# A change to a kernel

A Trainium2 kernel in raw Bass. Each change is traced through the code before it is run; then its result is given, and at the end why.

## The kernel

This version passes the check below. Parts that the changes do not touch are left out, as marked.

~~~python
from contextlib import ExitStack
import concourse.bass as bass
from concourse import mybir
F32 = mybir.dt.float32
F16 = mybir.dt.float16
BF16 = mybir.dt.bfloat16
I32 = mybir.dt.int32
U32 = mybir.dt.uint32
ALU = mybir.AluOpType
ACT = mybir.ActivationFunctionType
AX = mybir.AxisListType
P = 128
LN_EPS = 1e-5
NORM_EPS = 1e-12
def gps_layer(nc, x, src, dst, w_qkv, b_qkv, w_lr, b_r, w_proj, b_proj, temp,
              w1, b1, wg, bg, wd, bd, rows_sorted, out):
    N, C = x.shape
    TP = 125
    T = N // TP
    KC = C // P
    NCH = src.shape[1]
    GC = 10
    NG = NCH // GC
    OHW = TP * (T - 1) + P
    H = temp.shape[1]
    D = C // H
    HG = P // D
    SC2 = float(D) ** 0.5
    SC = SC2 ** 0.5
    HID = w1.shape[2]
    KH = HID // P
    E = bg.shape[1]
    HALF = [(0, (N + 1) // 2), ((N + 1) // 2, N)]
    HW = HALF[0][1]
    BANK = 512
    SPLIT = [(0, BANK), (BANK, N)]
    assert N == T * TP and NG * GC == NCH and NG % 2 == 0 and H == 2 * HG
    with ExitStack() as ctx:
        def sb(name, shape, dt=F32):
            return ctx.enter_context(nc.sbuf_tensor(name, shape, dt))
        def sem(name):
            return ctx.enter_context(nc.semaphore(name))
        ps = ctx.enter_context(nc.psum_tensor("ps", [P, 8, BANK], F32))
        psf = ps[:, :, :].rearrange("p b n -> p (b n)")
        x_sb = sb("x_sb", [TP, T, C])
        src_i = sb("src_i", [TP, NCH], I32)
        dst_i = sb("dst_i", [TP, NCH], I32)
        wqkv_sb = sb("wqkv_sb", [P, KC, 3 * C])
        bqkv_sb = sb("bqkv_sb", [1, 3 * C])
        wlr_sb = sb("wlr_sb", [P, KC, 2 * C])
        wproj_sb = sb("wproj_sb", [P, KC, C])
        br_sb = sb("br_sb", [TP, C])
        bproj_sb = sb("bproj_sb", [TP, C])
        temp_sb = sb("temp_sb", [TP, H])
        w1_sb = sb("w1_sb", [P, KC, HID])
# ... lines 56 to 58 left out
        WD = E * KH * C
        OH = 2 * 2 * GC * OHW // 2
        BIG = 2 * KH * N
        LATE = -(-(OH - BIG) // (KH * C))
# ... lines 63 to 66 left out
        ident = sb("ident", [P, P])
        blk = sb("blk", [P, P])
        identh = sb("identh", [P, P], F16)
        node_ids = sb("node_ids", [TP, OHW], F16)
        ids_m1 = sb("ids_m1", [TP, OHW], F16)
        ones_c = sb("ones_c", [P, P])
# ... lines 73 to 77 left out
        src_f = sb("src_f", [TP, NCH])
        dst_f = sb("dst_f", [TP, NCH])
# ... lines 80 to 84 left out
        at_sb = sb("at_sb", [P, T * N])
        qk_sb = sb("qk_sb", [P, 2560])
        oh = mem[0:TP, WD + BIG - OH:WD + BIG].bitcast(BF16).rearrange("p (b w j n) -> p b w j n", b=2, w=2, j=GC)
# ... lines 88 to 93 left out
        RW = rows_sorted.shape[1]
        row = sb("row", [TP, T, RW])
        x2 = row[:, :, 0:C]
        x2n = row[:, :, C:2 * C]
        selp = row[:, :, 2 * C:2 * C + E]
        node = row[:, :, 2 * C + E]
        bn = sb("bn", [TP, T, 6])
        mv = sb("mv", [TP, T, 2])
        rstd = sb("rstd", [TP, T])
        xn = x2n
        xnT = sb("xnT", [P, KC, N])
        xb = sb("xb", [TP, T, C])
        qk = qk_sb[0:TP, :].rearrange("p (t c) -> p t c", t=T)
        sq = at_sb[0:TP, 0:T * 2 * C].rearrange("p (t c) -> p t c", t=T)
# ... lines 108 to 111 left out
        MA = sb("MA", [P, 2, P])
        ks = sb("ks", [P, 2])
        vs = sb("vs", [P, 2])
        NGB = 4
        g = qk_sb[0:TP, 0:NGB * 2 * HW].rearrange("p (b i n) -> p b i n", b=NGB, i=2)
        yT = sb("yT", [P, 2, N])
        uq = yT
        AT = at_sb[0:TP, :].rearrange("p (s n) -> p s n", s=T)
        cnt = sb("cnt", [TP, T])
        x2nT = xnT
        lg = sb("lg", [TP, T, E])
        mx = sb("mx", [TP, T])
        ex = sb("ex", [TP, T, E])
        se = sb("se", [TP, T])
# ... lines 126 to 131 left out
        pos_f = sb("pos_f", [TP, T])
# ... lines 133 to 141 left out
        in_bqkv = sem("in_bqkv")
# ... lines 143 to 149 left out
        pool_const = sem("pool_const")
# ... lines 151 to 153 left out
        flag_sum = sem("flag_sum")
        flags_ready = sem("flags_ready")
        oh_ready = sem("oh_ready")
        steps_ready = sem("steps_ready")
        half_ready = sem("half_ready")
        st_ps = sem("st_ps")
        A_left = sem("A_left")
        st_copied_a = sem("st_copied_a")
        st_copied_v = sem("st_copied_v")
        hl_ready = sem("hl_ready")
        oh_free = sem("oh_free")
        var_ready = sem("var_ready")
        std_ready = sem("std_ready")
        xn_ready = sem("xn_ready")
        xT_ps = sem("xT_ps")
        xT_ready = sem("xT_ready")
        qkv_ps = sem("qkv_ps")
        qkv_copied = sem("qkv_copied")
# ... lines 172 to 189 left out
        rp_ps = sem("rp_ps")
        x2_ready = sem("x2_ready")
# ... lines 192 to 200 left out
        rows_back = sem("rows_back")
        esum_ps = sem("esum_ps")
        eflags_ready = sem("eflags_ready")
        selT_ps = sem("selT_ps")
# ... lines 205 to 209 left out
        AW = TP + 1
        def a_block(s, t):
            return ps[:, s, AW * t:AW * (t + 1)] if t < 4 else ps[:, 5 + s // 4, AW * (s % 4):AW * (s % 4 + 1)]
        def count_parts():
            for s in range(T):
                yield tiles(AT[:, s, 0:4 * TP]), ps[0:TP, s, 0:4 * AW].rearrange("p (t n) -> p t n", n=AW)
            yield AT[:, 0:4, 4 * TP:N], ps[0:TP, 5, 0:4 * AW].rearrange("p (t n) -> p t n", n=AW)
            yield AT[:, 4, 4 * TP:N], ps[0:TP, 6, 0:AW]
        ACT_STEPS = (5, 6)
        def wide(b):
            return psf[:, BANK * b:BANK * b + T * P].rearrange("p (t n) -> p t n", n=P)[:, :, 0:TP]
        def wide_h(b):
            return ps[:, b, :].bitcast(F16)[:, 0:T * P].rearrange("p (t n) -> p t n", n=P)[:, :, 0:TP]
        ST_BANKS = (6, 7, 4, 5)
        def tiles(row):
            return row.rearrange("p (t n) -> p t n", n=TP)
        units = [(hg, hf, m, pr) for hg in range(2) for hf in range(2) for m in range(T) for pr in range(2)]
        SLOTS = 3
        block = ctx.enter_context(nc.Block())
        @block.sync
        def _(sp):
            sp.dma_start(src_i[:, :], src).then_inc(in_e, 16)
            sp.dma_start(dst_i[:, :], dst).then_inc(in_e, 16)
            sp.dma_start(wqkv_sb[:, :, :], w_qkv).then_inc(in_wqkv, 16)
            sp.dma_start(bqkv_sb[:, :], b_qkv).then_inc(in_bqkv, 16)
            sp.dma_start(wlr_sb[:, :, :], w_lr).then_inc(in_wlr, 16)
            sp.dma_start(br_sb[:, :], b_r.partition_broadcast(TP)).then_inc(in_bias, 16)
            sp.dma_start(bproj_sb[:, :], b_proj.partition_broadcast(TP)).then_inc(in_bias, 16)
            sp.dma_start(temp_sb[:, :], temp.partition_broadcast(TP)).then_inc(in_bias, 16)
            sp.dma_start(wproj_sb[:, :, :], w_proj).then_inc(in_wproj, 16)
            sp.dma_start(w1_sb[:, :, :], w1).then_inc(in_w1, 16)
            sp.dma_start(b1_sb[:, :], b1).then_inc(in_gate, 16)
            sp.dma_start(wg_sb[:, :, :], wg).then_inc(in_gate, 16)
            sp.dma_start(bg_sb[:, :], bg.partition_broadcast(TP)).then_inc(in_gate, 16)
            sp.dma_start(bd_sb[:, :], bd).then_inc(in_bd, 16)
            for e in range(E):
                if e == E - LATE:
                    sp.wait_ge(A_done, 1)
                sp.dma_start(wd_sb[:, e, :, :], wd[:, e, :, :]).then_inc(in_wd, 16)
            sp.wait_ge(rows_sent, 16 * T)
            sp.dma_start(row[:, :, :], rows_sorted.rearrange("(t p) c -> p t c", p=TP)).then_inc(rows_back, 16)
        @block.gpsimd
        def _(pool):
            made = [0]
            def step(ins):
                made[0] += 1
                ins.then_inc(pool_chain, 1)
                pool.wait_ge(pool_chain, made[0])
# ... lines 258 to 269 left out
            step(nc.gpsimd.tensor_copy(identh[:, :], ident[:, :]))
            nc.gpsimd.memset(zeros[:, :], 0.0).then_inc(pool_const, 1)
            step(nc.gpsimd.iota(erank[:, :], pattern=[[-1, E]], base=E, channel_multiplier=0,
                                allow_small_or_imprecise_dtypes=True))
# ... lines 274 to 280 left out
            step(nc.gpsimd.affine_select(out=tri[:, :], in_=tri[:, :], compare_op=ALU.is_gt, fill=0.0,
                                         base=0, pattern=[[1, TP]], channel_multiplier=-1))
            nc.gpsimd.memset(z[:, :, C:C + 1], 1.0).then_inc(pool_const, 1)
            pool.wait_ge(in_x, 16)
            pool.wait_ge(in_bias, 48)
# ... lines 286 to 289 left out
            nc.gpsimd.iota(node, pattern=[[TP, T]], base=0, channel_multiplier=1,
                           allow_small_or_imprecise_dtypes=True).then_inc(pool_const, 1)
            for t in range(T):
                pool.wait_ge(scales_ready, 1)
# ... lines 294 to 301 left out
                ins.then_inc(hl_ready, 1)
            pool.wait_ge(pool_const, 3)
            pool.wait_ge(pos_ready, 1)
            for t in range(T):
                nc.gpsimd.indirect_dma_start(rows_sorted, bass.IndirectOffsetOnAxis(pos[:, t:t + 1], 0),
                                             row[:, t, :], None).then_inc(rows_sent, 16)
            for t in range(T):
                pool.wait_ge(acc_ready, T * E + t + 1)
                nc.gpsimd.indirect_dma_start(out, bass.IndirectOffsetOnAxis(node_u[:, t:t + 1], 0),
                                             x2[:, t, :], None).then_inc(out_sent, 16)
            pool.wait_ge(out_sent, 16 * T)
        @block.scalar
        def _(act):
            act.dma_start(x_sb[:, :, :], x.rearrange("(t p) c -> p t c", p=TP)).then_inc(in_x, 16)
            act.wait_ge(var_ready, 1)
            nc.scalar.activation(rstd[:, :], rstd[:, :], ACT.Sqrt).then_inc(std_ready, 1)
            for c in range(KC):
                act.wait_ge(xT_ps, c + 1)
                nc.scalar.copy(tiles(xnT[:, c, :]), wide(2 * c)).then_inc(xT_ready, 1)
            for t in range(T):
                act.wait_ge(qkv_ps, t + 1)
                nc.scalar.copy(qk[:, t, :], ps[0:TP, 6 + t % 2, :])
                nc.scalar.activation(sq[:, t, :], ps[0:TP, 6 + t % 2, :], ACT.Square)
                nc.scalar.copy(v[:, t, :], ps[0:TP, 4 + t % 2, 0:C])
                if t == 0:
                    act.wait_ge(pool_const, 2)
                nc.scalar.copy(z[:, t, 0:C], ps[0:TP, 4 + t % 2, C:2 * C]).then_inc(qkv_copied, 1)
            act.wait_ge(half_ready, 1)
            def steps(first, last):
                with act.Fori(first, last) as i:
                    for b in range(2):
                        act.wait_ge(oh_free, 2 * i + b + 1)
                        for j in range(ACT_STEPS[b]):
                            col = i * (2 * GC) + (b * GC + j)
                            ins = nc.scalar.activation(oh[:, b, 1, j, :], ids_m1[:, :], ACT.Sign,
                                                       bias=half_dst[:, bass.ds(col, 1)])
                        ins.then_inc(steps_ready, 1)
            steps(0, 1)
            act.wait_ge(norm_sq, 1)
            nc.scalar.activation(nrm[:, 0, :, :], nrm[:, 0, :, :], ACT.Sqrt, scale=SC2)
            nc.scalar.activation(nrm[:, 1, :, :], nrm[:, 1, :, :], ACT.Sqrt).then_inc(norm_sd, 1)
            steps(1, NG // 2)
            act.wait_ge(A_done, 1)
            for counts, sums in count_parts():
                nc.scalar.copy(counts, sums[..., 0:TP]).then_inc(A_left, 1)
            for c in range(2):
                act.wait_ge(qkT_ps, c + 1)
                nc.scalar.copy(tiles(qT[:, c, :]), wide(2 * c)).then_inc(qkT_copied, 1)
            for n in range(0, 2 * H, 2):
                act.wait_ge(st_ps, n + 1)
                nc.scalar.copy(tiles(st[:, n % 2, n // 2, :]), wide_h(ST_BANKS[n % 4])).then_inc(st_copied_a, 1)
            for u, (hg, hf, m, pr) in enumerate(units):
                lo, hi = HALF[hf]
                w = hi - lo
                act.wait_ge(s_ps, u + 1)
                if u >= NGB:
                    act.wait_ge(g_used, (u - NGB) // 2 + 1)
                b = 2 * (u % SLOTS)
                nc.scalar.activation(g[:, u % NGB, :, 0:w], ps[0:TP, b:b + 2, 0:w], ACT.Square,
                                     bias=sc2_col[0:TP, :]).then_inc(g_ready, 1)
            act.wait_ge(var_ready, 2)
            nc.scalar.activation(rstd[:, :], rstd[:, :], ACT.Sqrt).then_inc(std_ready, 1)
            for c in range(KC):
                act.wait_ge(xT_ps, KC + c + 1)
                nc.scalar.copy(tiles(x2nT[:, c, :]), wide(2 * c)).then_inc(xT_ready, 1)
            act.wait_ge(in_gate, 48)
            def hidden(again):
                for k in range(KH):
                    act.wait_ge(f_ps, again * KH + k + 1)
                    nc.scalar.activation(hT[:, k, :], psf[:, 1024 * (k % 2):1024 * (k % 2) + N], ACT.Gelu,
                                         bias=b1_sb[:, k:k + 1]).then_inc(h_ready, 1)
            hidden(0)
            act.wait_ge(ex_in, 1)
            nc.scalar.activation(ex[:, :, :], lg[:, :, :], ACT.Exp).then_inc(ex_ready, 1)
            for c in range(KC):
                act.wait_ge(xT_ps, 2 * KC + c + 1)
                nc.scalar.copy(tiles(x2nT[:, c, :]), wide(2 * c)).then_inc(xT_ready, 1)
            hidden(1)
        @block.vector
        def _(dve):
            made = [0]
            def step(ins):
                made[0] += 1
                ins.then_inc(dve_chain, 1)
                dve.wait_ge(dve_chain, made[0])
# ... lines 387 to 389 left out
            step(nc.vector.tensor_copy(dst_f[:, :], dst_i[:, :]))
            nc.vector.tensor_scalar(half_dst[:, :], dst_f[:, :], -1.0, 0.5, ALU.mult, ALU.add).then_inc(half_ready, 1)
            dve.wait_ge(pool_chain, 3)
            step(nc.vector.tensor_tensor(ge, dst_f[:, None, :].broadcast_to([TP, T + 1, NCH]),
                                         thr[:, :, None].broadcast_to([TP, T + 1, NCH]), ALU.is_ge))
            step(nc.vector.tensor_tensor(inr, ge[:, 0:T, :], ge[:, 1:T + 1, :], ALU.subtract))
            nc.vector.tensor_reduce(in_tile[:, :, :], inr.rearrange("p k (g j) -> p k g j", j=GC),
                                    AX.X, ALU.add).then_inc(flag_rows, 1)
            dve.wait_ge(in_x, 16)
            for t in range(T):
                step(nc.vector.bn_stats(bn[:, t, :], x_sb[:, t, :]))
                step(nc.vector.bn_aggr(mv[:, t, :], bn[:, t, :]))
            nc.vector.tensor_scalar(rstd[:, :], mv[:, :, 1], LN_EPS, None, ALU.add).then_inc(var_ready, 1)
            dve.wait_ge(flag_sum, 1)
            dve.wait_ge(pool_chain, 3 + T)
# ... lines 405 to 410 left out
            nc.vector.tensor_copy(flags[:, :], flag_g[:, :]).then_inc(flags_ready, 1)
            dve.wait_ge(std_ready, 1)
            step(nc.vector.reciprocal(rstd[:, :], rstd[:, :]))
            for t in range(T):
                ins = nc.vector.tensor_scalar(xn[:, t, :], x_sb[:, t, :], mv[:, t, 0:1], rstd[:, t:t + 1],
                                              ALU.subtract, ALU.mult)
            ins.then_inc(xn_ready, 1)
            def fill(first, last):
                with dve.Fori(first, last) as i:
                    for b in range(2):
                        dve.wait_ge(oh_free, 2 * i + b + 1)
                        for j in range(GC):
                            col = i * (2 * GC) + (b * GC + j)
                            ins = nc.vector.tensor_scalar(oh[:, b, 0, j, :], node_ids[:, :],
                                                          src_f[:, bass.ds(col, 1)], None, ALU.is_equal)
                            if j >= ACT_STEPS[b]:
                                ins = nc.vector.tensor_scalar(oh[:, b, 1, j, :], ids_m1[:, :],
                                                              dst_f[:, bass.ds(col, 1)], 2.0, ALU.is_ge, ALU.mult)
                        ins.then_inc(oh_ready, 1)
            fill(0, 1)
            dve.wait_ge(qkv_copied, T)
            for w in range(2):
                ins = nc.vector.tensor_reduce(
                    nrm[:, w, :, :], sq[:, :, w * C:(w + 1) * C].rearrange("p t (h d) -> p t h d", d=D),
                    AX.X, ALU.add)
            ins.then_inc(norm_sq, 1)
            fill(1, 2)
# ... lines 438 to 441 left out
            nc.vector.scalar_tensor_tensor(nrm[:, 0, :, :], nrm[:, 0, :, :], SC2,
                                           temp_sb[:, None, :].broadcast_to([TP, T, H]), ALU.mult, ALU.mult)
            nc.vector.tensor_scalar(nrm[:, 1, :, :], nrm[:, 1, :, :], SC, None, ALU.mult).then_inc(scales_ready, 1)
            fill(2, NG // 2)
            for n, (counts, sums) in enumerate(count_parts()):
                dve.wait_ge(A_left, n + 1)
                nc.vector.tensor_tensor(counts, sums[..., 1:AW], counts, ALU.subtract).then_inc(A_copied, 1)
            dve.wait_ge(m_ps, 1)
            for hg in range(2):
# ... lines 451 to 455 left out
            for n in range(1, 2 * H, 2):
                dve.wait_ge(st_ps, n + 1)
                nc.vector.tensor_copy(tiles(st[:, n % 2, n // 2, :]), wide_h(ST_BANKS[n % 4])).then_inc(st_copied_v, 1)
            for hg in range(2):
                dve.wait_ge(u_ps, hg + 1)
# ... lines 461 to 463 left out
            for hg in range(2):
                dve.wait_ge(n_ps, hg + 1)
                nc.vector.tensor_scalar(rn[:, hg, :], psf[:, 1024 * hg:1024 * hg + N],
                                        2.0 * N * SC2 * SC2, None, ALU.add).then_inc(n_ready, 1)
            dve.wait_ge(n_ready, 2)
            for hg in range(2):
                step(nc.vector.reciprocal(rn[:, hg, :], rn[:, hg, :]))
            for k in range(4):
                hg, (lo, hi) = k // 2, HALF[k % 2]
                dve.wait_ge(g_used, T * (k + 1))
                nc.vector.scalar_tensor_tensor(yT[:, hg, lo:hi], ps[:, 6 + k % 2, 0:hi - lo], vs[:, hg:hg + 1],
                                               rn[:, hg, lo:hi], ALU.add, ALU.mult).then_inc(y_ready, 1)
            dve.wait_ge(xb_ready, 1)
            for t in range(T):
                dve.wait_ge(rp_ps, t + 1)
                a = ps[0:TP, 2 * (t % 2), :]
                r = ps[0:TP, 2 * (t % 2) + 1, :]
                step(nc.vector.tensor_scalar(cnt[:, t:t + 1], a[:, C:C + 1], 2.0, None, ALU.max))
                step(nc.vector.reciprocal(cnt[:, t:t + 1], cnt[:, t:t + 1]))
                step(nc.vector.scalar_tensor_tensor(x2[:, t, :], a[:, 0:C], cnt[:, t:t + 1], xb[:, t, :],
                                                    ALU.mult, ALU.add))
                nc.vector.tensor_tensor(x2[:, t, :], x2[:, t, :], r[:, 0:C], ALU.add).then_inc(x2_ready, 1)
                dve.wait_ge(x2_ready, t + 1)
                step(nc.vector.bn_stats(bn[:, t, :], x2[:, t, :]))
                step(nc.vector.bn_aggr(mv[:, t, :], bn[:, t, :]))
            nc.vector.tensor_scalar(rstd[:, :], mv[:, :, 1], LN_EPS, None, ALU.add).then_inc(var_ready, 1)
            dve.wait_ge(std_ready, 2)
            step(nc.vector.reciprocal(rstd[:, :], rstd[:, :]))
            for t in range(T):
                ins = nc.vector.tensor_scalar(x2n[:, t, :], x2[:, t, :], mv[:, t, 0:1], rstd[:, t:t + 1],
                                              ALU.subtract, ALU.mult)
            ins.then_inc(xn_ready, 1)
            dve.wait_ge(lg_ps, 1)
            dve.wait_ge(in_gate, 48)
            step(nc.vector.tensor_tensor(lg[:, :, :], ps[0:TP, 4, 0:T * E].rearrange("p (t e) -> p t e", e=E),
                                         bg_sb[:, None, :].broadcast_to([TP, T, E]), ALU.add))
            step(nc.vector.tensor_reduce(mx[:, :], lg[:, :, :], AX.X, ALU.max))
            mxb = mx[:, :, None].broadcast_to([TP, T, E])
            nc.vector.tensor_tensor(lg[:, :, :], lg[:, :, :], mxb, ALU.subtract).then_inc(ex_in, 1)
            dve.wait_ge(ex_in, 1)
            step(nc.vector.scalar_tensor_tensor(eq[:, :, :], lg[:, :, :], 0.0,
# ... lines 505 to 507 left out
            nc.vector.tensor_tensor(eq[:, :, :], eq[:, :, :], rk[:, :, None].broadcast_to([TP, T, E]),
                                    ALU.is_equal).then_inc(rank_in, 1)
            dve.wait_ge(rank_in, 1)
            dve.wait_ge(ex_ready, 1)
# ... lines 512 to 519 left out
            step(nc.vector.tensor_tensor(at_e[:, :, :], inc[:, :, :], tot[:, :, :], ALU.subtract))
            step(nc.vector.tensor_tensor(at_e[:, :, :], at_e[:, :, :], pre, ALU.add))
            step(nc.vector.tensor_tensor(at_e[:, :, :], at_e[:, :, :], eq[:, :, :].rearrange("p t e -> p e t"),
                                         ALU.mult))
            step(nc.vector.tensor_reduce(pos_f[:, :], at_e[:, :, :].rearrange("p e t -> p t e"), AX.X, ALU.add))
            nc.vector.tensor_copy(pos[:, :], pos_f[:, :]).then_inc(pos_ready, 1)
            dve.wait_ge(rows_back, 16)
            nc.vector.tensor_copy(node_u[:, :], node)
            dve.wait_ge(esum_ps, 1)
            step(nc.vector.tensor_scalar(eflag_f[:, :, :], ps[0:1, 4, 64:64 + T * E].rearrange(
                "p (t e) -> p t e", e=E), 0.0, None, ALU.is_gt))
            step(nc.vector.tensor_tensor(eflag_f[:, :, :], eflag_f[:, :, :],
                                         bits[:, :, None].broadcast_to([1, T, E]), ALU.mult))
            step(nc.vector.tensor_reduce(eflag_g[:, :], eflag_f[:, :, :].rearrange("p t e -> p e t"),
                                         AX.X, ALU.add))
            nc.vector.tensor_copy(eflags[:, :], eflag_g[:, :]).then_inc(eflags_ready, 1)
            dve.wait_ge(selT_ps, 1)
            nc.vector.tensor_copy(tiles(selT[:, :]), wide(5)[0:E]).then_inc(selT_ready, 1)
            for t in range(T):
                dve.wait_ge(bd_ps, t + 1)
                nc.vector.tensor_tensor(x2[:, t, :], x2[:, t, :], ps[0:TP, t, 0:C], ALU.add
                                        ).then_inc(acc_ready, 1)
            with dve.Fori(0, E) as e:
                for t in range(T):
                    dve.wait_ge(e_ps, e * T + (t + 1))
                    dve.wait_ge(acc_ready, e * T + (t + 1))
                    nc.vector.scalar_tensor_tensor(x2[:, t, :], ps[0:TP, t, 0:C],
                                                   row[:, t, bass.ds(e + 2 * C, 1)], x2[:, t, :],
                                                   ALU.mult, ALU.add).then_inc(acc_ready, 1)
        @block.tensor
        def _(pe):
            mm = nc.tensor.matmul
            pe.sem_inc(oh_free, 2)
            pe.wait_ge(pool_const, 1)
            pe.wait_ge(flag_rows, 1)
            mm(ps[0:1, 6, 0:T * NG], ones_c[0:TP, 0:1], in_tile[:, :, :].rearrange("p k g -> p (k g)"),
               start=True, stop=True).then_inc(flag_sum, 1)
            pe.wait_ge(xn_ready, 1)
            for c in range(KC):
                for t in range(T):
                    ins = nc.tensor.transpose(wide(2 * c)[:, t, :], xn[:, t, P * c:P * (c + 1)], ident[0:TP, 0:TP])
                ins.then_inc(xT_ps, 1)
            pe.wait_ge(in_wqkv, 16)
            pe.wait_ge(in_bqkv, 16)
            pe.wait_ge(in_wlr, 16)
            pe.wait_ge(xT_ready, KC)
            for t in range(T):
                if t >= 2:
                    pe.wait_ge(qkv_copied, t - 1)
                own = slice(TP * t, TP * (t + 1))
                for c in range(KC):
                    mm(ps[0:TP, 6 + t % 2, :], xnT[:, c, own], wqkv_sb[:, c, 0:2 * C], start=(c == 0), stop=False)
                mm(ps[0:TP, 6 + t % 2, :], ones_c[0:1, 0:TP], bqkv_sb[:, 0:2 * C], start=False, stop=True)
                b = 4 + t % 2
                for c in range(KC):
                    mm(ps[0:TP, b, 0:C], xnT[:, c, own], wqkv_sb[:, c, 2 * C:3 * C], start=(c == 0), stop=False)
                mm(ps[0:TP, b, 0:C], ones_c[0:1, 0:TP], bqkv_sb[:, 2 * C:3 * C], start=False, stop=True)
                for c in range(KC):
                    ins = mm(ps[0:TP, b, C:2 * C], xnT[:, c, own], wlr_sb[:, c, 0:C], start=(c == 0),
                             stop=(c == KC - 1))
                ins.then_inc(qkv_ps, 1)
            pe.wait_ge(qkv_copied, T)
            pe.wait_ge(flags_ready, 1)
            for b in range(7):
                mm(ps[:, b, :], zeros[:, 0:P], zeros[:, :], start=True, stop=False, skip_group_check=True)
            with pe.Fori(0, NG // 2) as i:
                for b in range(2):
                    has = pe.value_load(flags[0:1, bass.ds(i * 2 + b, 1)])
                    pe.wait_ge(oh_ready, 2 * i + b + 1)
                    pe.wait_ge(steps_ready, 2 * i + b + 1)
                    for t in range(T):
# ... lines 591 to 596 left out
                    mm(ps[:, 6, 256:384], zeros[:, 0:P], zeros[:, 0:P], start=False, stop=False,
                       skip_group_check=True).then_inc(oh_free, 1)
            for b in range(7):
                ins = mm(ps[:, b, 0:2], zeros[:, 0:P], zeros[:, 0:2], start=False, stop=True, skip_group_check=True)
            ins.then_inc(A_done, 1)
            pe.wait_ge(hl_ready, T)
            for c in range(2):
# ... lines 604 to 606 left out
                ins.then_inc(qkT_ps, 1)
            pe.wait_ge(pool_const, 2)
            pe.wait_ge(A_copied, T + 2)
            for hg in range(2):
# ... lines 611 to 647 left out
            def scores(u):
                hg, hf, m, pr = units[u]
                lo, hi = HALF[hf]
                if u >= SLOTS:
                    pe.wait_ge(g_ready, u - SLOTS + 1)
                for i in range(2):
                    h = HG * hg + 2 * pr + i
                    ins = mm(ps[0:TP, 2 * (u % SLOTS) + i, 0:hi - lo], st[:, 1, h, TP * m:TP * (m + 1)],
                             st[:, 0, h, lo:hi], start=True, stop=True)
                ins.then_inc(s_ps, 1)
# ... lines 658 to 683 left out
            for t in range(T):
                if t >= 2:
                    pe.wait_ge(x2_ready, t - 1)
                own = slice(TP * t, TP * (t + 1))
                b = 2 * (t % 2)
                for s in range(T):
                    mm(ps[0:TP, b, 0:C + 1], AT[:, s, own], z[:, s, :], start=(s == 0), stop=(s == T - 1))
                for c in range(KC):
                    mm(ps[0:TP, b + 1, 0:C], xnT[:, c, own], wlr_sb[:, c, C:2 * C], start=(c == 0), stop=False)
                for c in range(KC):
                    ins = mm(ps[0:TP, b + 1, 0:C], yT[:, c, own], wproj_sb[:, c, :], start=False,
                             stop=(c == KC - 1))
                ins.then_inc(rp_ps, 1)
            def hidden(again):
                for c in range(KC):
                    for t in range(T):
                        ins = nc.tensor.transpose(wide(2 * c)[:, t, :], x2n[:, t, P * c:P * (c + 1)],
                                                  ident[0:TP, 0:TP])
                    ins.then_inc(xT_ps, 1)
                if again:
                    selp2 = row[:, :, 2 * C:2 * C + E]
                    for t in range(T):
                        ins = mm(ps[0:1, 4, 64 + E * t:64 + E * (t + 1)], ones_c[0:TP, 0:1], selp2[:, t, :],
                                 start=True, stop=True)
                    ins.then_inc(esum_ps, 1)
                    for t in range(T):
                        ins = nc.tensor.transpose(wide(5)[0:E, t, :], selp2[:, t, :], ident[0:TP, 0:TP])
                    ins.then_inc(selT_ps, 1)
                pe.wait_ge(xT_ready, (2 + again) * KC)
                for k in range(KH):
                    if k >= 2:
                        pe.wait_ge(h_ready, again * KH + k - 1)
                    for lo, hi in SPLIT:
                        for c in range(KC):
                            ins = mm(psf[:, 1024 * (k % 2) + lo:1024 * (k % 2) + hi],
                                     w1_sb[:, c, P * k:P * (k + 1)], x2nT[:, c, lo:hi],
                                     start=(c == 0), stop=(c == KC - 1))
                    ins.then_inc(f_ps, 1)
            pe.wait_ge(xn_ready, 2)
            pe.wait_ge(in_w1, 16)
            hidden(0)
            pe.wait_ge(in_gate, 48)
            pe.wait_ge(h_ready, KH)
            for t in range(T):
                for k in range(KH):
                    ins = mm(ps[0:TP, 4, E * t:E * (t + 1)], hT[:, k, TP * t:TP * (t + 1)], wg_sb[:, k, :],
                             start=(k == 0), stop=(k == KH - 1))
            ins.then_inc(lg_ps, 1)
            pe.wait_ge(rank_in, 1)
            sel = eq[:, :, :].rearrange("p t e -> p (t e)")
            mm(ps[0:TP, 5, 0:T * E], tri[:, :], sel, start=True, stop=True)
            mm(ps[0:TP, 6, 0:T * E], ones_c[0:TP, 0:TP], sel, start=True, stop=True).then_inc(rank_ps, 1)
            pe.wait_ge(rows_back, 16)
            hidden(1)
            pe.wait_ge(h_ready, 2 * KH)
            pe.wait_ge(selT_ready, 1)
            pe.wait_ge(in_bd, 16)
            for t in range(T):
                mm(ps[0:TP, t, 0:C], selT[:, TP * t:TP * (t + 1)], bd_sb[:, :],
                   start=True, stop=True).then_inc(bd_ps, 1)
            pe.wait_ge(in_wd, 16 * E)
            pe.wait_ge(eflags_ready, 1)
            with pe.Fori(0, E) as e:
                has = pe.value_load(eflags[0:1, bass.ds(e, 1)])
                for t in range(T):
# ... lines 749 to 754 left out
                    with pe.Else():
                        mm(ps[0:TP, t, 0:C], zeros[:, 0:TP], zeros[:, 0:C], start=True, stop=True).then_inc(e_ps, 1)
_OUT = (625, 256)
def kernel(**inputs):
# ... lines 759 to 761 left out
    a = {k: np.asarray(v) for k, v in inputs.items()}
    def rows(w, k):
        return np.ascontiguousarray(w.reshape(k, 128, -1).transpose(1, 0, 2))
    tp = 125
# ... lines 766 to 784 left out
    args = [nc.dram_tensor(f"in_{n}", v.shape, mybir.dt.from_np(v.dtype), kind="ExternalInput").ap()
            for n, v in arrays.items()]
    out = nc.dram_tensor("out_0", _OUT, F32, kind="ExternalOutput").ap()
    rows_sorted = nc.dram_tensor("rows_sorted", (625, 521), F32, kind="Internal").ap()
# ... lines 789 to 792 left out
~~~

## The check

Each version is built for the chip and then run in the instruction-level simulator with its race detector on. The run must end, and the outputs must be finite and agree with the reference within bounds. A version can fail by a data race, a semaphore race, a deadlock, NaN or inf, wrong values, a read of memory that it has not written, or a refusal by the build. The simulator fills memory that was never written with NaN and refuses most reads of bytes that still belong to an earlier tile.

## Change 1, to the kernel above

~~~diff
--- before.py
+++ after.py
@@ -46,7 +46,7 @@
         src_i = sb("src_i", [TP, NCH], I32)
         dst_i = sb("dst_i", [TP, NCH], I32)
         wqkv_sb = sb("wqkv_sb", [P, KC, 3 * C])
-        bqkv_sb = sb("bqkv_sb", [1, 3 * C])
+        bqkv_sb = sb("bqkv_sb", [TP, 3 * C])
         wlr_sb = sb("wlr_sb", [P, KC, 2 * C])
         wproj_sb = sb("wproj_sb", [P, KC, C])
         br_sb = sb("br_sb", [TP, C])
@@ -116,6 +116,9 @@
         g = qk_sb[0:TP, 0:NGB * 2 * HW].rearrange("p (b i n) -> p b i n", b=NGB, i=2)
         yT = sb("yT", [P, 2, N])
         uq = yT
+        PW = N + N % 2
+        perm = at_sb[0:TP, 0:T * PW // 2].bitcast(BF16).rearrange("p (t n) -> p t n", t=T)
+        xs = qk_sb[0:TP, 0:3 * T * C // 2].bitcast(BF16).rearrange("p (i t c) -> p i t c", i=3, t=T)
         AT = at_sb[0:TP, :].rearrange("p (s n) -> p s n", s=T)
         cnt = sb("cnt", [TP, T])
         x2nT = xnT
@@ -157,6 +160,15 @@
         steps_ready = sem("steps_ready")
         half_ready = sem("half_ready")
         st_ps = sem("st_ps")
+        z_copied = sem("z_copied")
+        sq_ready = sem("sq_ready")
+        var2_ready = sem("var2_ready")
+        std2_ready = sem("std2_ready")
+        xn2_ready = sem("xn2_ready")
+        x2T_ps = sem("x2T_ps")
+        x2T_ready = sem("x2T_ready")
+        xs_ready = sem("xs_ready")
+        perm_ready = sem("perm_ready")
         A_left = sem("A_left")
         st_copied_a = sem("st_copied_a")
         st_copied_v = sem("st_copied_v")
@@ -220,6 +232,8 @@
             return psf[:, BANK * b:BANK * b + T * P].rearrange("p (t n) -> p t n", n=P)[:, :, 0:TP]
         def wide_h(b):
             return ps[:, b, :].bitcast(F16)[:, 0:T * P].rearrange("p (t n) -> p t n", n=P)[:, :, 0:TP]
+        def x2T_bank(t):
+            return psf[:, 4 * BANK:].rearrange("p (c n) -> p c n", c=KC)[:, :, P * t:P * t + TP]
         ST_BANKS = (6, 7, 4, 5)
         def tiles(row):
             return row.rearrange("p (t n) -> p t n", n=TP)
@@ -231,7 +245,7 @@
             sp.dma_start(src_i[:, :], src).then_inc(in_e, 16)
             sp.dma_start(dst_i[:, :], dst).then_inc(in_e, 16)
             sp.dma_start(wqkv_sb[:, :, :], w_qkv).then_inc(in_wqkv, 16)
-            sp.dma_start(bqkv_sb[:, :], b_qkv).then_inc(in_bqkv, 16)
+            sp.dma_start(bqkv_sb[:, :], b_qkv.partition_broadcast(TP)).then_inc(in_bqkv, 16)
             sp.dma_start(wlr_sb[:, :, :], w_lr).then_inc(in_wlr, 16)
             sp.dma_start(br_sb[:, :], b_r.partition_broadcast(TP)).then_inc(in_bias, 16)
             sp.dma_start(bproj_sb[:, :], b_proj.partition_broadcast(TP)).then_inc(in_bias, 16)
@@ -318,14 +332,12 @@
             for c in range(KC):
                 act.wait_ge(xT_ps, c + 1)
                 nc.scalar.copy(tiles(xnT[:, c, :]), wide(2 * c)).then_inc(xT_ready, 1)
+            act.wait_ge(pool_const, 2)
             for t in range(T):
                 act.wait_ge(qkv_ps, t + 1)
-                nc.scalar.copy(qk[:, t, :], ps[0:TP, 6 + t % 2, :])
-                nc.scalar.activation(sq[:, t, :], ps[0:TP, 6 + t % 2, :], ACT.Square)
-                nc.scalar.copy(v[:, t, :], ps[0:TP, 4 + t % 2, 0:C])
-                if t == 0:
-                    act.wait_ge(pool_const, 2)
-                nc.scalar.copy(z[:, t, 0:C], ps[0:TP, 4 + t % 2, C:2 * C]).then_inc(qkv_copied, 1)
+                nc.scalar.copy(z[:, t, 0:C], ps[0:TP, 4 + t % 2, C:2 * C]).then_inc(z_copied, 1)
+                act.wait_ge(qkv_copied, t + 1)
+                nc.scalar.activation(sq[:, t, :], qk[:, t, :], ACT.Square).then_inc(sq_ready, 1)
             act.wait_ge(half_ready, 1)
             def steps(first, last):
                 with act.Fori(first, last) as i:
@@ -359,11 +371,12 @@
                 b = 2 * (u % SLOTS)
                 nc.scalar.activation(g[:, u % NGB, :, 0:w], ps[0:TP, b:b + 2, 0:w], ACT.Square,
                                      bias=sc2_col[0:TP, :]).then_inc(g_ready, 1)
-            act.wait_ge(var_ready, 2)
-            nc.scalar.activation(rstd[:, :], rstd[:, :], ACT.Sqrt).then_inc(std_ready, 1)
-            for c in range(KC):
-                act.wait_ge(xT_ps, KC + c + 1)
-                nc.scalar.copy(tiles(x2nT[:, c, :]), wide(2 * c)).then_inc(xT_ready, 1)
+            for t in range(T):
+                act.wait_ge(var2_ready, t + 1)
+                nc.scalar.activation(rstd[:, t:t + 1], rstd[:, t:t + 1], ACT.Sqrt).then_inc(std2_ready, 1)
+            for t in range(T):
+                act.wait_ge(x2T_ps, t + 1)
+                nc.scalar.copy(x2nT[:, :, TP * t:TP * (t + 1)], x2T_bank(t)).then_inc(x2T_ready, 1)
             act.wait_ge(in_gate, 48)
             def hidden(again):
                 for k in range(KH):
@@ -374,8 +387,8 @@
             act.wait_ge(ex_in, 1)
             nc.scalar.activation(ex[:, :, :], lg[:, :, :], ACT.Exp).then_inc(ex_ready, 1)
             for c in range(KC):
-                act.wait_ge(xT_ps, 2 * KC + c + 1)
-                nc.scalar.copy(tiles(x2nT[:, c, :]), wide(2 * c)).then_inc(xT_ready, 1)
+                act.wait_ge(xT_ps, KC + c + 1)
+                nc.scalar.copy(x2nT[:, c, :], psf[:, 1024 * c:1024 * c + N]).then_inc(xT_ready, 1)
             hidden(1)
         @block.vector
         def _(dve):
@@ -415,20 +428,30 @@
                 ins = nc.vector.tensor_scalar(xn[:, t, :], x_sb[:, t, :], mv[:, t, 0:1], rstd[:, t:t + 1],
                                               ALU.subtract, ALU.mult)
             ins.then_inc(xn_ready, 1)
+            def fill_chunk(b, j, col):
+                ins = nc.vector.tensor_scalar(oh[:, b, 0, j, :], node_ids[:, :], src_f[:, bass.ds(col, 1)], None,
+                                              ALU.is_equal)
+                if j >= ACT_STEPS[b]:
+                    ins = nc.vector.tensor_scalar(oh[:, b, 1, j, :], ids_m1[:, :], dst_f[:, bass.ds(col, 1)], 2.0,
+                                                  ALU.is_ge, ALU.mult)
+                if j == GC - 1:
+                    ins.then_inc(oh_ready, 1)
             def fill(first, last):
                 with dve.Fori(first, last) as i:
                     for b in range(2):
                         dve.wait_ge(oh_free, 2 * i + b + 1)
                         for j in range(GC):
-                            col = i * (2 * GC) + (b * GC + j)
-                            ins = nc.vector.tensor_scalar(oh[:, b, 0, j, :], node_ids[:, :],
-                                                          src_f[:, bass.ds(col, 1)], None, ALU.is_equal)
-                            if j >= ACT_STEPS[b]:
-                                ins = nc.vector.tensor_scalar(oh[:, b, 1, j, :], ids_m1[:, :],
-                                                              dst_f[:, bass.ds(col, 1)], 2.0, ALU.is_ge, ALU.mult)
-                        ins.then_inc(oh_ready, 1)
-            fill(0, 1)
-            dve.wait_ge(qkv_copied, T)
+                            fill_chunk(b, j, i * (2 * GC) + (b * GC + j))
+            dve.wait_ge(in_bqkv, 16)
+            dve.wait_ge(oh_free, 2)
+            for t in range(T):
+                dve.wait_ge(qkv_ps, t + 1)
+                nc.vector.tensor_tensor(qk[:, t, :], ps[0:TP, 6 + t % 2, :], bqkv_sb[:, 0:2 * C], ALU.add)
+                nc.vector.tensor_tensor(v[:, t, :], ps[0:TP, 4 + t % 2, 0:C], bqkv_sb[:, 2 * C:3 * C], ALU.add
+                                        ).then_inc(qkv_copied, 1)
+                for n in range(2 * GC * t // T, 2 * GC * (t + 1) // T):
+                    fill_chunk(n // GC, n % GC, n)
+            dve.wait_ge(sq_ready, T)
             for w in range(2):
                 ins = nc.vector.tensor_reduce(
                     nrm[:, w, :, :], sq[:, :, w * C:(w + 1) * C].rearrange("p t (h d) -> p t h d", d=D),
@@ -474,25 +497,32 @@
                 nc.vector.scalar_tensor_tensor(yT[:, hg, lo:hi], ps[:, 6 + k % 2, 0:hi - lo], vs[:, hg:hg + 1],
                                                rn[:, hg, lo:hi], ALU.add, ALU.mult).then_inc(y_ready, 1)
             dve.wait_ge(xb_ready, 1)
-            for t in range(T):
-                dve.wait_ge(rp_ps, t + 1)
-                a = ps[0:TP, 2 * (t % 2), :]
-                r = ps[0:TP, 2 * (t % 2) + 1, :]
-                step(nc.vector.tensor_scalar(cnt[:, t:t + 1], a[:, C:C + 1], 2.0, None, ALU.max))
-                step(nc.vector.reciprocal(cnt[:, t:t + 1], cnt[:, t:t + 1]))
-                step(nc.vector.scalar_tensor_tensor(x2[:, t, :], a[:, 0:C], cnt[:, t:t + 1], xb[:, t, :],
-                                                    ALU.mult, ALU.add))
-                nc.vector.tensor_tensor(x2[:, t, :], x2[:, t, :], r[:, 0:C], ALU.add).then_inc(x2_ready, 1)
-                dve.wait_ge(x2_ready, t + 1)
-                step(nc.vector.bn_stats(bn[:, t, :], x2[:, t, :]))
-                step(nc.vector.bn_aggr(mv[:, t, :], bn[:, t, :]))
-            nc.vector.tensor_scalar(rstd[:, :], mv[:, :, 1], LN_EPS, None, ALU.add).then_inc(var_ready, 1)
-            dve.wait_ge(std_ready, 2)
-            step(nc.vector.reciprocal(rstd[:, :], rstd[:, :]))
-            for t in range(T):
-                ins = nc.vector.tensor_scalar(x2n[:, t, :], x2[:, t, :], mv[:, t, 0:1], rstd[:, t:t + 1],
-                                              ALU.subtract, ALU.mult)
-            ins.then_inc(xn_ready, 1)
+            for t in range(T + 1):
+                if t < T:
+                    dve.wait_ge(rp_ps, t + 1)
+                    a = ps[0:TP, 2 * (t % 2), :]
+                    rest = ps[0:TP, 2 * (t % 2) + 1, :]
+                    step(nc.vector.tensor_scalar(cnt[:, t:t + 1], a[:, C:C + 1], 2.0, None, ALU.max))
+                    step(nc.vector.reciprocal(cnt[:, t:t + 1], cnt[:, t:t + 1]))
+                    step(nc.vector.scalar_tensor_tensor(x2[:, t, :], a[:, 0:C], cnt[:, t:t + 1], xb[:, t, :],
+                                                        ALU.mult, ALU.add))
+                    nc.vector.tensor_tensor(x2[:, t, :], x2[:, t, :], rest[:, 0:C], ALU.add).then_inc(x2_ready, 1)
+                    dve.wait_ge(x2_ready, t + 1)
+                    step(nc.vector.bn_stats(bn[:, t, :], x2[:, t, :]))
+                    step(nc.vector.bn_aggr(mv[:, t, :], bn[:, t, :]))
+                    nc.vector.tensor_scalar(rstd[:, t:t + 1], mv[:, t, 1:2], LN_EPS, None, ALU.add
+                                            ).then_inc(var2_ready, 1)
+                if t >= 1:
+                    dve.wait_ge(std2_ready, t)
+                    step(nc.vector.reciprocal(rstd[:, t - 1:t], rstd[:, t - 1:t]))
+                    nc.vector.tensor_scalar(x2n[:, t - 1, :], x2[:, t - 1, :], mv[:, t - 1, 0:1], rstd[:, t - 1:t],
+                                            ALU.subtract, ALU.mult).then_inc(xn2_ready, 1)
+            dve.wait_ge(xn2_ready, T)
+            step(nc.vector.tensor_copy(xs[:, 0], x2n))
+            step(nc.vector.tensor_tensor(v[:, :, :], x2n, xs[:, 0], ALU.subtract))
+            step(nc.vector.tensor_copy(xs[:, 1], v[:, :, :]))
+            step(nc.vector.tensor_tensor(v[:, :, :], v[:, :, :], xs[:, 1], ALU.subtract))
+            nc.vector.tensor_copy(xs[:, 2], v[:, :, :]).then_inc(xs_ready, 1)
             dve.wait_ge(lg_ps, 1)
             dve.wait_ge(in_gate, 48)
             step(nc.vector.tensor_tensor(lg[:, :, :], ps[0:TP, 4, 0:T * E].rearrange("p (t e) -> p t e", e=E),
@@ -523,6 +553,9 @@
                                          ALU.mult))
             step(nc.vector.tensor_reduce(pos_f[:, :], at_e[:, :, :].rearrange("p e t -> p t e"), AX.X, ALU.add))
             nc.vector.tensor_copy(pos[:, :], pos_f[:, :]).then_inc(pos_ready, 1)
+            for t in range(T):
+                nc.vector.tensor_scalar(perm[:, t, :], node_ids[:, 0:PW], pos_f[:, t:t + 1], None, ALU.is_equal
+                                        ).then_inc(perm_ready, 1)
             dve.wait_ge(rows_back, 16)
             nc.vector.tensor_copy(node_u[:, :], node)
             dve.wait_ge(esum_ps, 1)
@@ -560,25 +593,21 @@
                     ins = nc.tensor.transpose(wide(2 * c)[:, t, :], xn[:, t, P * c:P * (c + 1)], ident[0:TP, 0:TP])
                 ins.then_inc(xT_ps, 1)
             pe.wait_ge(in_wqkv, 16)
-            pe.wait_ge(in_bqkv, 16)
             pe.wait_ge(in_wlr, 16)
             pe.wait_ge(xT_ready, KC)
             for t in range(T):
                 if t >= 2:
                     pe.wait_ge(qkv_copied, t - 1)
+                    pe.wait_ge(z_copied, t - 1)
                 own = slice(TP * t, TP * (t + 1))
-                for c in range(KC):
-                    mm(ps[0:TP, 6 + t % 2, :], xnT[:, c, own], wqkv_sb[:, c, 0:2 * C], start=(c == 0), stop=False)
-                mm(ps[0:TP, 6 + t % 2, :], ones_c[0:1, 0:TP], bqkv_sb[:, 0:2 * C], start=False, stop=True)
-                b = 4 + t % 2
-                for c in range(KC):
-                    mm(ps[0:TP, b, 0:C], xnT[:, c, own], wqkv_sb[:, c, 2 * C:3 * C], start=(c == 0), stop=False)
-                mm(ps[0:TP, b, 0:C], ones_c[0:1, 0:TP], bqkv_sb[:, 2 * C:3 * C], start=False, stop=True)
-                for c in range(KC):
-                    ins = mm(ps[0:TP, b, C:2 * C], xnT[:, c, own], wlr_sb[:, c, 0:C], start=(c == 0),
-                             stop=(c == KC - 1))
+                for lo, hi, b, w in ((0, 2 * C, 6 + t % 2, wqkv_sb[:, :, 0:2 * C]),
+                                     (0, C, 4 + t % 2, wqkv_sb[:, :, 2 * C:3 * C]),
+                                     (C, 2 * C, 4 + t % 2, wlr_sb[:, :, 0:C])):
+                    for c in range(KC):
+                        ins = mm(ps[0:TP, b, lo:hi], xnT[:, c, own], w[:, c, :], start=(c == 0), stop=(c == KC - 1))
                 ins.then_inc(qkv_ps, 1)
             pe.wait_ge(qkv_copied, T)
+            pe.wait_ge(z_copied, T)
             pe.wait_ge(flags_ready, 1)
             for b in range(7):
                 mm(ps[:, b, :], zeros[:, 0:P], zeros[:, :], start=True, stop=False, skip_group_check=True)
@@ -694,33 +723,32 @@
                     ins = mm(ps[0:TP, b + 1, 0:C], yT[:, c, own], wproj_sb[:, c, :], start=False,
                              stop=(c == KC - 1))
                 ins.then_inc(rp_ps, 1)
+            for t in range(T):
+                pe.wait_ge(xn2_ready, t + 1)
+                for c in range(KC):
+                    ins = nc.tensor.transpose(x2T_bank(t)[:, c], x2n[:, t, P * c:P * (c + 1)], ident[0:TP, 0:TP])
+                ins.then_inc(x2T_ps, 1)
             def hidden(again):
-                for c in range(KC):
-                    for t in range(T):
-                        ins = nc.tensor.transpose(wide(2 * c)[:, t, :], x2n[:, t, P * c:P * (c + 1)],
-                                                  ident[0:TP, 0:TP])
-                    ins.then_inc(xT_ps, 1)
-                if again:
-                    selp2 = row[:, :, 2 * C:2 * C + E]
-                    for t in range(T):
-                        ins = mm(ps[0:1, 4, 64 + E * t:64 + E * (t + 1)], ones_c[0:TP, 0:1], selp2[:, t, :],
-                                 start=True, stop=True)
-                    ins.then_inc(esum_ps, 1)
-                    for t in range(T):
-                        ins = nc.tensor.transpose(wide(5)[0:E, t, :], selp2[:, t, :], ident[0:TP, 0:TP])
-                    ins.then_inc(selT_ps, 1)
-                pe.wait_ge(xT_ready, (2 + again) * KC)
                 for k in range(KH):
                     if k >= 2:
                         pe.wait_ge(h_ready, again * KH + k - 1)
+                    if again and k == KH // 2:
+                        pe.wait_ge(rows_back, 16)
+                        for t in range(T):
+                            ins = mm(ps[0:1, 4, 64 + E * t:64 + E * (t + 1)], ones_c[0:TP, 0:1], selp[:, t, :],
+                                     start=True, stop=True)
+                        ins.then_inc(esum_ps, 1)
+                        for t in range(T):
+                            ins = nc.tensor.transpose(wide(5)[0:E, t, :], selp[:, t, :], ident[0:TP, 0:TP])
+                        ins.then_inc(selT_ps, 1)
                     for lo, hi in SPLIT:
                         for c in range(KC):
                             ins = mm(psf[:, 1024 * (k % 2) + lo:1024 * (k % 2) + hi],
                                      w1_sb[:, c, P * k:P * (k + 1)], x2nT[:, c, lo:hi],
                                      start=(c == 0), stop=(c == KC - 1))
                     ins.then_inc(f_ps, 1)
-            pe.wait_ge(xn_ready, 2)
             pe.wait_ge(in_w1, 16)
+            pe.wait_ge(x2T_ready, T)
             hidden(0)
             pe.wait_ge(in_gate, 48)
             pe.wait_ge(h_ready, KH)
@@ -733,7 +761,15 @@
             sel = eq[:, :, :].rearrange("p t e -> p (t e)")
             mm(ps[0:TP, 5, 0:T * E], tri[:, :], sel, start=True, stop=True)
             mm(ps[0:TP, 6, 0:T * E], ones_c[0:TP, 0:TP], sel, start=True, stop=True).then_inc(rank_ps, 1)
-            pe.wait_ge(rows_back, 16)
+            pe.wait_ge(xs_ready, 1)
+            pe.wait_ge(perm_ready, T)
+            for c in range(KC):
+                for lo, hi in SPLIT:
+                    for n in range(3 * T):
+                        ins = mm(psf[:, 1024 * c + lo:1024 * c + hi], xs[:, n // T, n % T, P * c:P * (c + 1)],
+                                 perm[:, n % T, lo:hi], start=(n == 0), stop=(n == 3 * T - 1))
+                ins.then_inc(xT_ps, 1)
+            pe.wait_ge(xT_ready, 2 * KC)
             hidden(1)
             pe.wait_ge(h_ready, 2 * KH)
             pe.wait_ge(selT_ready, 1)
~~~

### Trace

1. Hunks in order.
- `bqkv_sb` grows from [1, 768] to [125, 768]; its DMA becomes a partition broadcast.
- New views: `perm` (bf16, over `at_sb`), `xs` (bf16, over `qk_sb`). Nine new semaphores. `x2T_bank` over PSUM banks 4 to 7.
- ScalarE qkv loop: copies only `z` from bank `4 + t % 2`, squares `qk` from SBUF; `z_copied`, `sq_ready`.
- ScalarE second norm: per-tile Sqrt (`var2_ready`, `std2_ready`), per-tile copy from `x2T_bank` (`x2T_ps`, `x2T_ready`); last `xT_ps` wait becomes `KC + c + 1`.
- VectorE: adds the bias out of banks `6 + t % 2` and `4 + t % 2` into `qk` and `v`, with the first one-hot fill interleaved.
- VectorE second norm per tile; three-way bf16 split into `xs` using `v` as scratch; `perm` from `pos_f`.
- TensorE: bias matmuls removed, `z_copied` waits added; per-tile transposes; `selp` work moved to `k == KH // 2`; permutation matmuls into banks 0 to 3.

2. Constants. `_OUT = (625, 256)` gives N = 625, C = 256, T = 5, KC = 2, GC = 10, PW = 626, OHW = 628. `rows_sorted` width 521 = 512 + E + 1 gives E = 8. KH is set by a shape that is not printed.

3. The qkv banks, tile 0. TensorE writes bank 6 columns 0:512, bank 4 columns 0:256 (v) and bank 4 columns 256:512 (z), then increments `qkv_ps` once, to 1. The second `start=True` in bank 4 clears bits only, after the v group has ended, so the v data stays.
ScalarE: `act.wait_ge(qkv_ps, t + 1)`, then `nc.scalar.copy(z[:, t, 0:C], ps[0:TP, 4 + t % 2, C:2 * C])`, a read of bank 4, partitions 0 to 124.
VectorE: `dve.wait_ge(qkv_ps, t + 1)`, then the add into `qk` from bank 6, then the add into `v` from `ps[0:TP, 4 + t % 2, 0:C]`, a read of bank 4, partitions 0 to 124.

4. Does anything order these two reads of bank 4? ScalarE's wait `act.wait_ge(qkv_copied, t + 1)` stands after the `z` copy, so it orders only the Square. VectorE's loop waits on `in_bqkv`, `oh_free` and `qkv_ps`, never on `z_copied`. For t = 0 both engines are released by the same increment. For t = 2, ScalarE has seen `qkv_copied` at 2, which covers VectorE's tiles 0 and 1, not tile 2 in bank 4. For t = 4 it has seen 4, again one short. In the kernel before the change, ScalarE alone read these banks. The Trainium skill, "PSUM — Partial Sum Buffer", states that two different engines on one bank and quadrant collide, a ScalarE read against a VectorE read included, and whether they touch the same bytes or disjoint columns. The two reads share all four quadrants. This is an unordered pair in one bank on each of the five tiles.

5. Reuse of those banks by TensorE. Tile 2 waits `qkv_copied >= 1` and `z_copied >= 1`; tile 4 waits for 3 and 3, which covers tile 2. The zeroing of banks 0 to 6 waits for both at 5. `qkv_copied` sits on the `v` add, behind the `qk` add in VectorE's in-order queue. Write after read is covered. The removed `pe.wait_ge(in_bqkv, 16)` reappears as `dve.wait_ge(in_bqkv, 16)` before the only readers.

6. Interleaved fill. n runs over 0:4, 4:8, 8:12, 12:16, 16:20; `oh_ready` rises at n = 9 and n = 19, reaching 2 as `fill(0, 1)` did. `oh_free` is 2 from `pe.sem_inc(oh_free, 2)` and cannot rise until the adjacency loop, which follows `qkv_copied >= 5`. `sq` is read after `sq_ready >= 5`. No cycle: ScalarE waits on VectorE, VectorE on TensorE, TensorE on tiles two back.

7. Second norm. `x2T_bank(t)` views 2048 columns as [2, 1024]: c = 0 is banks 4 and 5, c = 1 banks 6 and 7. Tiles 0 to 3 occupy columns 0, 128, 256, 384 of banks 4 and 6; tile 4 starts at 512, in banks 5 and 7. TensorE transposes tile t after `xn2_ready >= t + 1` only. ScalarE copies tile t after `x2T_ps >= t + 1`.
Can ScalarE's read of tile 0 meet TensorE's write of tile 1, 2 or 3 in banks 4 and 6? ScalarE's copies follow all five Sqrt steps, so `var2_ready` is 5. VectorE raises that in trip t = 4, after `xn2_ready` 3 was issued in trip 3, so the operand of tile 2 exists; but TensorE waits on no `x2T_ready` between tiles, and ScalarE waits only for `x2T_ps >= 1` before copy 0. Tile 3's `x2n` is written in trip 4 after `var2_ready` 5, at about the moment ScalarE runs Sqrt 4 and copy 0. The write of tile 3 and the read of tile 0 share banks 4 and 6 with nothing between them: a second bank conflict.

8. Overwrite of `xnT` by `x2nT` copies. Copy t follows `x2T_ps`, which sits on a transpose issued after all `rp_ps` matmuls; the Trainium skill, "TensorE: Matmul & The Clock Gate", states that matmuls complete in program order. Those reads of `xnT` are finished. Banks 6 and 7 were last read for `yT`, before VectorE's `xn2_ready`.

9. `xs` takes 3·5·256/2 = 1920 of 2560 words of `qk_sb`; `perm` takes 5·626/2 = 1565 of 3125 words of `at_sb`. `g` is dead: VectorE passed `g_used >= 20`. `AT` is dead: VectorE passed `rp_ps >= 5`. `xs[:, 0]` is read from `x2n` after `xn2_ready >= 5`, each link through `step`. `node_ids[:, 0:626]` fits in 628; `pos_f` was written under `step`. The last TensorE readers of `v`, and other views placed over these buffers, are in lines left out.

10. Counts. `xT_ps`: 2 from the first transposes, then 3 and 4 from the permutation matmuls, matching waits `KC + c + 1` = 3, 4. `xT_ready` reaches 4 = `2 * KC`. Each output, 0:512 or 512:625, lies in one bank; both operands are bf16 with K = 125. Copy c = 0 reads banks 0 and 1 while c = 1 writes banks 2 and 3. Earlier Gelu reads ended at `h_ready >= KH`. `rows_back` does not depend on `hidden(1)`, so the moved wait closes no cycle; `wide(5)` in banks 5 and 6 is written after `rows_back`, which follows `pos_ready`.

11. Space: `bqkv_sb` keeps 3072 bytes per partition and the new tensors are views, so no growth.

12. Weighing. The build has no printed reason to refuse, and the counts close without a hang. Two PSUM bank conflicts remain. The first met is step 4: ScalarE's `z` copy and VectorE's `v` add read bank 4 under the same `qkv_ps` value, unordered on every schedule. The second is step 7, a TensorE write against a ScalarE read in banks 4 and 6. The forecast is a data race reported as a bank conflict, at the first qkv tile, or at the second norm's transposes if read against read is let through.

Verdict before the run: it fails with a data race (chance of passing: 14 in 100).

### Result

The version failed with a data race.

~~~text
PsumBankConflict: PSUM bank conflict (core 0): Activation READ(ps) and the earlier DVE READ(ps) both use PSUM bank 4, partitions 0-31, and nothing orders them: the earlier instruction is DVE instruction #30 and engine Activation is only synchronized with DVE instructions through #28.
Prior Instruction I-624 : DVE TensorTensor out=[dt.float32@v_set:[[1280, 125], [1, 256]]] in=[dt.float32@ps_set+2048:[[4096, 125], [1, 256]], dt.float32@bqkv_sb_set+512:[[768, 125], [1, 256]]] op=AluOpType.add  update:S[qkv_copied]++1
Current Instruction I-228 : ACT TensorCopy wait:S[qkv_ps]>=1 out=[dt.float32@z_set:[[1285, 125], [1, 256]]] in=[dt.float32@ps_set+2304:[[4096, 125], [1, 256]]]  update:S[z_copied]++1
~~~

## Trying a fix

Step 4 found it: DVE #30, the `v` add, and the `z` copy both read bank 4, while Activation knows DVE only through #28. Each `v` add must wait for its tile's `z` copy. Step 7's transpose-write against copy-read pair needs ordering too.

~~~diff
--- before.py
+++ after.py
@@ -376,5 +376,5 @@
                 nc.scalar.activation(rstd[:, t:t + 1], rstd[:, t:t + 1], ACT.Sqrt).then_inc(std2_ready, 1)
             for t in range(T):
-                act.wait_ge(x2T_ps, t + 1)
+                act.wait_ge(x2T_ps, T)
                 nc.scalar.copy(x2nT[:, :, TP * t:TP * (t + 1)], x2T_bank(t)).then_inc(x2T_ready, 1)
             act.wait_ge(in_gate, 48)
@@ -448,4 +448,5 @@
                 dve.wait_ge(qkv_ps, t + 1)
                 nc.vector.tensor_tensor(qk[:, t, :], ps[0:TP, 6 + t % 2, :], bqkv_sb[:, 0:2 * C], ALU.add)
+                dve.wait_ge(z_copied, t + 1)
                 nc.vector.tensor_tensor(v[:, t, :], ps[0:TP, 4 + t % 2, 0:C], bqkv_sb[:, 2 * C:3 * C], ALU.add
                                         ).then_inc(qkv_copied, 1)
~~~

Each `v` add now follows its `z` copy, and ScalarE waits on `qkv_copied` only after that copy, so no cycle arises. The `x2T` copies start after all five transposes; TensorE waits for none of them before that. Counts stay the same. The remaining risk is a hidden fault in the reuse of `v`, `qk_sb` or `at_sb`, whose other views are partly left out, or in the permutation matmuls. Chance of passing: 82 in 100.

The patched version passed the check.

The run confirms that both waits together pass the check and that no later fault stops it; the patched version was not run on a chip, and no run tested the `x2T_ps` hunk alone. The patch cures the bank 4 fault. The order that it picks is not the only one: a `z` copy that waits for its tile's `v` add would keep the two reads apart as well (not run). It gives up overlap between copies and transposes: tiles 0 to 3 wait for tile 4 too, though that one uses banks 5 and 7. A bank per tile in `x2T_bank`, which now spans four banks, is another place to mend.

## Why change 1 failed

The rule is in the Trainium skill, "PSUM — Partial Sum Buffer": two engines must not use one bank and quadrant at once, two reads of disjoint columns included. Before the change ScalarE alone read these banks in the loop, so its own queue kept the reads apart. A chip is harmed where the reads overlap: status 1004 and mostly wrong read data (not run).

The trace in hindsight. Step 4 decided it: it named the two reads, the bank, the tile and the rule. The result settles the doubt of step 12: read against read is not let through.

Step 7's conflict is not shown by a run, since the failing run stopped before it and the patched version already orders that pair. Step 9 left the last readers of `v` to left-out lines, and step 8 took the last read of banks 6 and 7 from printed lines alone. The patch touches neither `xs`, `perm` nor the `v` scratch, and the patched version passes the simulator.

To carry over. When a change splits the evacuation of a PSUM bank between ScalarE and VectorE, and both touch the same quadrant, check that a semaphore orders the two readers against each other: a common wait on the matmul does not, and disjoint columns of one bank and quadrant still collide.
